# A change to a kernel

A Trainium2 kernel in raw Bass. Each change is traced through the code before it is run; then its result is given, and at the end why.

## The kernel

This version passes the check below. Parts that the changes do not touch are left out, as marked.

~~~python
import concourse.bass as bass
from concourse import mybir
from contextlib import ExitStack
F32 = mybir.dt.float32
I32 = mybir.dt.int32
ALU = mybir.AluOpType
ACT = mybir.ActivationFunctionType
AX = mybir.AxisListType
P = 128
N = 3125
NB = 25
NP = NB * P
D = 256
# ... lines 14 to 18 left out
T = 418
ER = P * T
EF = 8
SF = 4
PAIR = 2 * P
NPR = (E + NB * (PAIR - 1)) // PAIR
GP = 4
GT = 2 * GP
NG = NPR // GP
S = 3
NT = 2 * NPR
# ... lines 30 to 33 left out
assert NPR % (2 * GP) == 0 and NG % S == 1 and NB % U == 0 and T % 22 == 0
def wait(eng, sem, value):
    if isinstance(value, int) and value <= 0:
        return
    eng.wait_ge(sem, value)
    if not isinstance(value, int):
        eng.nop(nofuse=True)
def at(tensor, index):
    if isinstance(index, int):
        return tensor[:, index, :]
    return tensor[:, bass.ds(index, 1), :].rearrange("p a b -> p (a b)")
def spread(ap, axis, count):
    shape = list(ap.shape)
    shape.insert(axis, count)
    return ap.unsqueeze(axis).broadcast_to(shape)
def load_blocks(nc, engine, c, o, first, count):
    _, blocks = nc.values_load_multi_w_load_instructions(
        c.block_i[0:1, o, bass.ds(first + GP, count)], engines=[engine], min_val=0, max_val=NB - 1,
        skip_runtime_bounds_check_because="the table of blocks holds none above NB - 1")
    return blocks
class Stage:
# ... lines 55 to 66 left out
    def sb(self, name, shape, dt=F32):
        return self.stack.enter_context(self.nc.sbuf_tensor(f"{self.name}_{name}", shape, dt))
    def ps(self, name, shape, dt=F32):
        return self.stack.enter_context(self.nc.psum_tensor(f"{self.name}_{name}", shape, dt))
    def sem(self, name):
        self.sems.append(self.stack.enter_context(self.nc.semaphore(f"{self.name}_{name}")))
        return self.sems[-1]
    def block(self):
        return self.stack.enter_context(self.nc.Block())
def constants(nc, c):
    with Stage(nc, "const") as st:
        filled, counted, made = st.sem("filled"), st.sem("counted"), st.sem("made")
        count_i, turns_i = st.sb("count_i", [P, P], I32), st.sb("turns_i", [P, NPR], I32)
        edge_i = st.sb("edge_i", [P, T], I32)
# ... lines 81 to 102 left out
def load_edges(nc, c, a):
    with Stage(nc, "edges") as st:
        ints = [st.sb(f"int{k}", [P, T], I32) for k in range(3)]
# ... lines 106 to 109 left out
        cleared, landed, packed, counted, summed, stored = (
            st.sem(x) for x in ("cleared", "landed", "packed", "counted", "summed", "stored"))
# ... lines 112 to 115 left out
        def _(sp):
            sp.wait_ge(cleared, 1)
            for to, source, w in ((ints[0], a["src"], 1), (ints[1], a["dst"], 1), (ints[2], a["edge_type_3"], 1),
# ... lines 119 to 121 left out
                rows = flat[0:whole * T * w].rearrange("(p t) -> p t", t=T * w)
                rest = flat[whole * T * w:E * w].rearrange("(p t) -> p t", p=1)
                sp.dma_start(to[0:cut, :], rows[0:cut, :]).then_inc(landed, 16)
                sp.dma_start(to[cut:whole, :], rows[cut:whole, :]).then_inc(landed, 16)
# ... lines 126 to 158 left out
def count_pairs(st, c, dve, then):
    size, size_i, nothing = st.sb("size", [P, 2, NB]), st.sb("size_i", [P, 2, NB], I32), st.sb("nil", [P, NB])
# ... lines 161 to 168 left out
def pair_tables(st, c):
# ... lines 170 to 172 left out
    done, tables_ready = st.sem("done"), st.sem("tables_ready")
# ... lines 174 to 196 left out
def fetch_pairs(nc, sp, c, landed):
    K = 8
    with sp.Fori(0, NPR // K) as i:
        _, starts = nc.values_load_multi_w_load_instructions(
            c.start_i[0:1, bass.ds(i * K, K)], engines=[mybir.EngineType.SP], min_val=0, max_val=E,
            skip_runtime_bounds_check_because="the table of starts holds none above E")
        for k in range(K):
            sp.dma_start(c.meta[:, bass.ds((i * K + k) * 2, 2), :].rearrange("p k f -> p (k f)"),
                         c.edge_rows[bass.ds(starts[k], PAIR), :].rearrange("(p k) f -> p (k f)", k=2)
                         ).then_inc(landed, 16)
def rank_sources(nc, c):
    with Stage(nc, "rank") as st:
        key, key_i = st.sb("key", [P, T]), st.sb("key_i", [P, T], I32)
# ... lines 210 to 213 left out
        done, held_ready, above_ready = st.sem("done"), st.sem("held_ready"), st.sem("above_ready")
# ... lines 215 to 252 left out
def scatter_sources(nc, c):
    B = T // 22
    C = 11
    with Stage(nc, "scatter") as st:
        place = [st.sb(f"place{h}", [P, B], I32) for h in range(2)]
        rows = [st.sb(f"rows{h}", [P, B, SF]) for h in range(2)]
        high_i, high, low = st.sb("high_i", [P, 2, T], I32), st.sb("high", [P, 2, T]), st.sb("low", [P, 2, T])
        lows = [st.sb(f"lows{h}", [P, 2, C, P]) for h in range(2)]
        highs = [st.sb(f"highs{h}", [P, 2, C, NB]) for h in range(2)]
        blank = st.sb("blank", [P, NT * SF])
        sums = [st.ps(f"sums{o}", [P, NB]) for o in range(2)]
        degree, seen = st.sb("degree", [P, 2, NB]), st.sb("seen", [P, 2, NB])
        copied, made, blanked = st.sem("copied"), st.sem("made"), st.sem("blanked")
        stored = [st.sem(f"stored{h}") for h in range(2)]
        split, marked, hot, used, summed = (st.sem(x) for x in ("split", "marked", "hot", "used", "summed"))
        safe, rooted, landed = st.sem("safe"), st.sem("rooted"), st.sem("landed")
# ... lines 269 to 279 left out
        def _(pool):
            def scatter(i, h):
# ... lines 282 to 284 left out
                pool.tensor_copy(place[h][:, :], c.place[:, bass.ds(col, B)])
                pool.tensor_copy(rows[h][:, :, :], c.by_source[:, bass.ds(col, B), :]).then_inc(copied, 1)
                wait(pool, copied, i * 2 + h + 1)
                for k in range(B):
                    pool.indirect_dma_start(c.source_rows, bass.IndirectOffsetOnAxis(ap=place[h][:, k:k + 1], axis=0),
                                            rows[h][:, k, :], None).then_inc(stored[h], 16)
# ... lines 291 to 293 left out
            with pool.Fori(1, T // (2 * B)) as i:
# ... lines 295 to 299 left out
        def _(dve):
# ... lines 301 to 313 left out
            with dve.Fori(0, T // (2 * C)) as i:
                for h in range(2):
                    g = i * 2 + h
                    tiles = bass.ds(g * C, C)
# ... lines 318 to 341 left out
        def _(pe):
            for o in (SRC, DST):
                pe.matmul(sums[o][:, :], c.zeros[:, :], c.zeros[:, :NB], start=True, stop=False).then_inc(used, 1)
            with pe.Fori(0, T // (2 * C)) as i:
# ... lines 346 to 355 left out
def load_pairs(nc, c):
    with Stage(nc, "meta") as st:
        rows = st.sb("rows", [P, NT, SF])
        landed, done, shifted = st.sem("landed"), st.sem("done"), st.sem("shifted")
        key = [st.sb(f"key{o}", [P, NT]) for o in range(2)]
        index, edge = st.sb("index", [P, NT]), st.sb("edge", [P, NT])
        other = [st.ps(f"other{k}", [P, NT]) for k in range(2)]
        block = st.block()
        @block.sync
        def _(sp):
            sp.dma_start(rows[:, :, :].rearrange("p (j k) f -> p j (k f)", k=2),
# ... lines 367 to 369 left out
        def _(dve):
# ... lines 371 to 375 left out
            for o, source in ((DST, c.meta), (SRC, rows)):
# ... lines 377 to 382 left out
                then(dve.tensor_scalar(index[:, :], source[:, :, 0], float(NP - 1), None, ALU.min))
                then(dve.tensor_copy(c.index[:, o, :], index[:, :]))
                if o == DST:
                    then(dve.scalar_tensor_tensor(c.typed_index[:, :], c.meta[:, :, 2], float(NP), index[:, :],
                                                  ALU.mult, ALU.add))
            dve.tensor_copy(c.weight[:, :], rows[:, :, 2])
# ... lines 389 to 397 left out
def normalize(nc, c, name, source, target, relu=False, gain=None, bias=None, add_to=None):
    with Stage(nc, name) as st:
# ... lines 400 to 402 left out
        done, safe, rooted, counted = st.sem("done"), st.sem("safe"), st.sem("rooted"), st.sem("counted")
        centered, gained, biased, ended = (st.sem(x) for x in ("centered", "gained", "biased", "ended"))
        block = st.block()
        @block.vector
        def _(dve):
# ... lines 408 to 412 left out
            with dve.Fori(0, NB // U) as i:
# ... lines 414 to 427 left out
            with dve.Fori(0, NB // U) as i:
# ... lines 429 to 431 left out
                for s in range(U):
                    t = i * U + s
                    dve.tensor_scalar(scaled[s][:, :] if own else at(target, t), at(source, t),
                                      mean[:, bass.ds(t, 1)], gap[:, bass.ds(t, 1)], ALU.subtract,
# ... lines 436 to 457 left out
def each_block(eng, body):
    with eng.Fori(0, NB // 2) as i:
# ... lines 460 to 462 left out
def copy_blocks(block, source, here, here_ready, flipped):
    @block.gpsimd
    def _(pool):
# ... lines 466 to 471 left out
        with pool.Fori(1, NB // 2) as i:
# ... lines 473 to 475 left out
def linear(nc, c, name, source, weights, columns, finish, after=None):
    with Stage(nc, name) as st:
        here, here_ready = [st.sb(f"here{s}", [P, D]) for s in range(2)], st.sem("here_ready")
# ... lines 479 to 481 left out
        flipped, turned_ready, product_ready, product_free = (
            st.sem(x) for x in ("flipped", "turned_ready", "product_ready", "product_free"))
        stored = st.sem("stored")
# ... lines 485 to 487 left out
        def _(pe):
# ... lines 489 to 502 left out
            with pe.Fori(0, NB // 2) as i:
# ... lines 504 to 509 left out
        def _(act):
# ... lines 511 to 517 left out
            with act.Fori(1, NB // 2) as i:
# ... lines 519 to 521 left out
        @block.vector
        def _(dve):
            def end(t, s):
                wait(dve, product_ready, t + 1)
                finish(dve, t, s, product[s]).then_inc(product_free, 1)
            each_block(dve, end)
        if after is not None:
            @block.sync
            def _(sp):
                sp.wait_ge(product_free, NB + 2)
                after(sp, stored)
def two_layers(nc, c, name, source, w1, b1, chunks, func, w2, finish):
    with Stage(nc, name) as st:
        here, here_ready = [st.sb(f"here{s}", [P, D]) for s in range(2)], st.sem("here_ready")
        turned = [st.sb(f"turned{s}", [P, 2, P]) for s in range(2)]
        hidden = [st.sb(f"hidden{s}", [P, chunks, P]) for s in range(2)]
        flips = st.ps("flips", [P, 2, P])
        before = [st.ps(f"before{s}", [P, chunks, P]) for s in range(2)]
        product = [st.ps(f"product{s}", [P, D]) for s in range(2)]
        flipped, turned_ready, before_ready, hidden_ready, product_ready, product_free = (
            st.sem(x) for x in ("flipped", "turned_ready", "before_ready", "hidden_ready", "product_ready",
                                "product_free"))
        block = st.block()
        copy_blocks(block, source, here, here_ready, flipped)
        @block.tensor
        def _(pe):
            def flip(t, s):
                wait(pe, here_ready, t + 1)
                wait(pe, turned_ready, t + 1)
                for k in range(2):
                    last = pe.transpose(flips[:, k, :], here[s][:, k * P:(k + 1) * P], c.ident[:, :])
                last.then_inc(flipped, 1)
            def up(t, s):
                wait(pe, turned_ready, t + 2)
                for j in range(chunks):
                    for k in range(2):
                        last = pe.matmul(before[s][:, j, :], w1[:, k, j * P:(j + 1) * P], turned[s][:, k, :],
                                         start=k == 0, stop=k == 1)
                last.then_inc(before_ready, 1)
            def down(t, s):
                wait(pe, hidden_ready, t + 1)
                wait(pe, product_free, t + 1)
                for j in range(chunks):
                    last = pe.matmul(product[s][:, :], hidden[s][:, j, :], w2[:, j, :], start=j == 0,
                                     stop=j == chunks - 1)
                last.then_inc(product_ready, 1)
            pe.sem_inc(product_free, 2)
            pe.sem_inc(turned_ready, 1)
            flip(0, 0)
            up(0, 0)
            with pe.Fori(0, NB // 2) as i:
                flip(i * 2 + 1, 1)
                up(i * 2 + 1, 1)
                down(i * 2, 0)
                flip(i * 2 + 2, 0)
                up(i * 2 + 2, 0)
                down(i * 2 + 1, 1)
            down(NB - 1, 0)
        @block.scalar
        def _(act):
            def turn(t, s):
                wait(act, flipped, t + 1)
                act.activation(turned[s][:, :, :], flips[:, :, :], ACT.Copy).then_inc(turned_ready, 1)
            def through(t, s):
                wait(act, before_ready, t + 1)
                for j in range(chunks):
                    last = act.activation(hidden[s][:, j, :], before[s][:, j, :], func, bias=b1[:, j:j + 1])
                last.then_inc(hidden_ready, 1)
            turn(0, 0)
            with act.Fori(0, NB // 2) as i:
                turn(i * 2 + 1, 1)
                through(i * 2, 0)
                turn(i * 2 + 2, 0)
                through(i * 2 + 1, 1)
            through(NB - 1, 0)
        @block.vector
        def _(dve):
            def end(t, s):
                wait(dve, product_ready, t + 1)
                finish(dve, t, s, product[s]).then_inc(product_free, 1)
# ... lines 602 to 629 stand in the diff
            def hots(n, h):
                for u in range(GT):
                    t = n * GT + u
                    if weighted:
                        last = dve.tensor_scalar(hot[h][:, u, :], c.count[:, :], c.local[:, o, bass.ds(t, 1)],
                                                 c.weight[:, bass.ds(t, 1)], ALU.is_equal, ALU.mult)
                    else:
                        last = dve.tensor_scalar(hot[h][:, u, :], c.count[:, :], c.local[:, o, bass.ds(t, 1)],
                                                 None, ALU.is_equal)
                last.then_inc(hot_ready, 1)
            def adds(n):
                blocks = load_blocks(nc, mybir.EngineType.DVE, c, o, n * GP, GP)
                for q in range(GP):
                    wait(dve, sums_ready, n * GP + q + 1 + 2 * GP)
                    wait(dve, sums_free, n * GP + q + 2)
                    to = at(target, blocks[q])[:, 0:D]
                    dve.tensor_tensor(to, to, sums[q % 2][:, :], ALU.add).then_inc(sums_free, 1)
            hots(0, 0)
            with dve.Fori(0, NG // 2 - 1) as i:
                hots(i * 2 + 1, 1)
                adds(i * 2)
                hots(i * 2 + 2, 0)
                adds(i * 2 + 1)
            hots(NG - 1, 1)
            adds(NG - 2)
            adds(NG - 1)
        @block.tensor
        def _(pe):
            pe.sem_inc(sums_ready, 2 * GP)
            with pe.Fori(0, NG // 2) as i:
# ... lines 660 to 667 stand in the diff
                                             start=k == 0, stop=k == 1)
                        last.then_inc(sums_ready, 1)
def fetch(nc, name, copies):
    with Stage(nc, name) as st:
        landed = st.sem("landed")
        block = st.block()
        @block.sync
        def _(sp):
            for to, source in copies:
                sp.dma_start(to, source).then_inc(landed, 16)
            sp.wait_ge(landed, 16 * len(copies))
def attend(nc, c, name, table, width, values, typed, encode=None):
    index_of = c.typed_index if typed else c.index[:, DST, :]
    with Stage(nc, name) as st:
        index = [st.sb(f"index{s}", [P, GT], I32) for s in range(S)]
        rows = [st.sb(f"rows{s}", [P, GT, width]) for s in range(S)]
        hot = [st.sb(f"hot{s}", [P, GT, P]) for s in range(S)]
        fresh = [st.sb(f"fresh{s}", [P, GT, H]) for s in range(S)]
        turned = [st.sb(f"turned{s}", [P, GT, P]) for s in range(S)]
        score = [st.sb(f"score{s}", [P, GT, H]) for s in range(S)]
        prods = [st.sb(f"prods{k}", [P, 2, D]) for k in range(2)]
        weighted = [st.sb(f"weighted{q}", [P, 2, VC]) for q in range(GP)]
        flat, run = st.sb("flat", [GT * H, 2, P]), st.sb("run", [GT * H, P])
        reach = st.sb("reach", [P, GT, H + 1])
        missing, raised, highest = st.sb("missing", [P, GT]), st.sb("raised", [P, GT, H]), st.sb("highest", [P, GP, H])
        before, shrink = st.sb("before", [P, H]), st.sb("shrink", [P, H])
        below, prob = st.sb("below", [P, GT, H]), st.sb("prob", [P, GT, H])
        flips = st.ps("flips", [P, GT // 2, P])
        held = GP if typed else 2
        query = [st.ps(f"query{k}", [P, 2, D]) for k in range(held)]
        small = st.ps("small", [P, 512])
        sums = [st.ps(f"sums{k}", [P, VC]) for k in range(2)]
        flat_ps = small[0:GT * H, 0:2 * P].rearrange("p (a e) -> p a e", a=2)
        back_ps = small[:, 256:256 + GT * H].rearrange("p (u h) -> p u h", h=H)
        tops_ps = small[:, 320:320 + GT * (H + 1)].rearrange("p (u h) -> p u h", h=H + 1)
        top_ps = small[:, 392:392 + GT * H].rearrange("p (u h) -> p u h", h=H)
        if not typed:
            fields = st.sb("fields", [P, GT * EF])
            fields_t = st.sb("fields_t", [GT * EF, P])
            code = [st.sb(f"code{k}", [P, 2, D]) for k in range(2)]
            ends = st.sb("ends", [P, GT, H])
            extra, code_ps = st.ps("extra", [P, P + GT * H]), st.ps("code_ps", [P, 2, D])
            fields_ps = extra[0:GT * EF, 0:P]
            ends_ps = extra[:, P:P + GT * H].rearrange("p (u h) -> p u h", h=H)
            fields_ready, fields_flipped, fields_turned, coded, code_ready, ends_ready = (
                st.sem(x) for x in ("fields_ready", "fields_flipped", "fields_turned", "coded", "code_ready",
                                    "ends_ready"))
        landed = [st.sem(f"landed{s}") for s in range(S)]
        (copied, hot_ready, flipped, turned_ready, query_ready, multiplied, score_ready, flat_ready,
         flat_copied, run_ready, back_ready, reach_ready, tops_ready, topped, top_ready, below_ready, prob_ready,
         weighted_ready, sums_ready, added, step) = (
            st.sem(x) for x in ("copied", "hot_ready", "flipped", "turned_ready", "query_ready",
                                "multiplied", "score_ready", "flat_ready", "flat_copied", "run_ready", "back_ready",
                                "reach_ready", "tops_ready", "topped", "top_ready", "below_ready", "prob_ready",
                                "weighted_ready", "sums_ready", "added", "step"))
        block = st.block()
        def two(q):
            return slice(2 * q, 2 * q + 2)
        def pipelined(eng, begin, body):
            begin()
            body(0, 0, 0, 2)
            with eng.Fori(0, (NG - S - 1) // S) as i:
                for k in range(1, S + 1):
                    body(i * S + k, k % S, i + k // S, 2)
            for n in range(NG - S, NG):
                body(n, n % S, n // S, min(NG - 1 - n, 2))
        def after(n, s, i):
            return n + 1, (s + 1) % S, i + (s + 1) // S
        @block.gpsimd
        def _(pool):
            def gather(n, s):
                wait(pool, weighted_ready, (n - (S - 1)) * GP)
                pool.tensor_copy(index[s][:, :], index_of[:, bass.ds(n * GT, GT)]).then_inc(copied, 1)
                wait(pool, copied, n + 1)
                for u in range(GT):
                    pool.indirect_dma_start(rows[s][:, u, :], None, table,
                                            bass.IndirectOffsetOnAxis(ap=index[s][:, u:u + 1], axis=0)
                                            ).then_inc(landed[s], 16)
            for n in range(S):
                gather(n, n)
            with pool.Fori(1, NG // S) as i:
                for s in range(S):
                    gather(i * S + s, s)
            for n in range(NG // S * S, NG):
                gather(n, n % S)
            for s in range(S):
                pool.wait_ge(landed[s], 16 * GT * len(range(s, NG, S)))
        @block.vector
        def _(dve):
            def hots(n, s):
                dve.tensor_tensor(hot[s][:, :, :], spread(c.count[:, :], 1, GT),
                                  spread(c.local[:, DST, bass.ds(n * GT, GT)], 2, P), ALU.is_equal)
                dve.tensor_copy(fresh[s][:, :, :], spread(c.fresh[:, bass.ds(n * GT, GT)], 2, H)
                                ).then_inc(hot_ready, 1)
            def product(n, s, i, q):
# ... lines 763 to 765 left out
                if typed:
                    dve.tensor_tensor(prods[q % 2][:, :, :], query[q % held][:, :, :], rows[s][:, two(q), 0:D],
                                      ALU.mult).then_inc(multiplied, 1)
                else:
# ... lines 770 to 772 left out
                    if q == GP - 1:
                        dve.tensor_tensor(ends[:, :, :], ends_ps, rows[s][:, :, VC:VC + H], ALU.add
# ... lines 775 to 790 left out
            def add(n, q, b):
                wait(dve, sums_ready, n * GP + q + 1)
# ... lines 793 to 798 left out
            def keep(n):
                wait(dve, back_ready, n + 1)
                flags = c.last[:, bass.ds(n * GT, GT)]
# ... lines 802 to 811 left out
            def body(n, s, i, more):
# ... lines 813 to 859 left out
                for q in range(GP):
                    dve.tensor_tensor(
                        weighted[q][:, :, :].rearrange("p k (h d) -> p k h d", h=H),
                        rows[s][:, two(q), values:values + VC].rearrange("p k (h d) -> p k h d", h=H),
# ... lines 864 to 882 left out
        def _(act):
# ... lines 884 to 895 left out
            def turn_fields(n):
                if not typed:
                    act.activation(fields[:, :], c.meta[:, bass.ds(n * GT, GT), :].rearrange("p u f -> p (u f)"),
# ... lines 899 to 929 left out
        def _(pe):
            def flip(n, s, half):
                if half == 0:
                    wait(pe, hot_ready, n + 1)
# ... lines 934 to 964 left out
            def total(n, s, q):
# ... lines 966 to 970 left out
                last.then_inc(sums_ready, 1)
# ... lines 972 to 1031 left out
def layer0(nc, c, a):
    with Stage(nc, "L0") as st:
# ... lines 1034 to 1040 left out
        def scale(dve, t, s, product):
            return dve.tensor_scalar(at(c.q, t)[:, 0:D], product[:, :], c.dinv[:, SRC, bass.ds(t, 1)] if not
# ... lines 1043 to 1046 left out
        with Stage(nc, "L0o") as so:
            part, mid = so.sb("part", [P, 2, D]), so.sem("mid")
# ... lines 1049 to 1056 left out
def degree_scale(nc, c, name, o, bias, residual):
    with Stage(nc, name) as st:
        done = st.sem("done")
# ... lines 1060 to 1073 left out
def layer1(nc, c, a):
    with Stage(nc, "L1") as st:
# ... lines 1076 to 1078 left out
        def scale(dve, t, s, product):
            return dve.tensor_scalar(at(c.q, t)[:, 0:D], product[:, :], c.dinv[:, DST, bass.ds(t, 1)] if not
# ... lines 1081 to 1084 left out
def queries_keys_values(nc, c, a, layer, mask):
    types, kinds = a["L2_gnn_W_Q"].shape[1], a["L2_gnn_W_E"].shape[1]
    table = c.kv_rows.rearrange("(y n) w -> n y w", y=kinds)
    parts = 2 + kinds
    with Stage(nc, f"qkv{layer}") as st:
        weights = st.sb("weights", [P, H, parts, HD])
        with Stage(nc, f"fold{layer}") as sf:
# ... lines 1092 to 1094 left out
            landed, scaled, flipped, turned, folded_ready = (
                sf.sem(x) for x in ("landed", "scaled", "flipped", "turned", "folded_ready"))
# ... lines 1097 to 1145 left out
        here_ready, flipped, turned_ready, product_ready, rows_ready, values_ready, ones_ready = (
            st.sem(x) for x in ("here_ready", "flipped", "turned_ready", "product_ready", "rows_ready",
                                "values_ready", "ones_ready"))
        stored = [st.sem(f"stored{s}") for s in range(2)]
        puts = 1 + kinds
        block = st.block()
        def lagged(eng, early, late):
# ... lines 1153 to 1156 left out
            with eng.Fori(2, NB // 2) as i:
# ... lines 1158 to 1170 left out
        def _(dve):
            def part(t, s):
                wait(dve, flipped, t - 1)
                for y in range(types):
                    factor = mask[:, y, bass.ds(t, 1)] if not isinstance(t, int) else mask[:, y, t:t + 1]
# ... lines 1176 to 1228 left out
        def _(sp):
            def put(t, s, i):
                nodes = bass.ds(t * P, P)
                wait(sp, values_ready, t + 1)
                wait(sp, rows_ready, t + 1)
                sp.dma_start(table[nodes, :, 0:D], key_rows[s][:, :, :]).then_inc(stored[s], 16)
                for y in range(kinds):
                    sp.dma_start(c.kv_rows[bass.ds(t * P + y * NP, P), D:D + VC], value_rows[s][:, :]
# ... lines 1237 to 1240 left out
def divide(nc, c, name, floor, finish):
    with Stage(nc, name) as st:
        total = st.sb("total", [P, NB * H])
        done = st.sem("done")
# ... lines 1245 to 1264 left out
def node_masks(nc, c, a, mask):
    with Stage(nc, "types") as st:
        kind_i, kind = st.sb("kind_i", [P, NB], I32), st.sb("kind", [P, NB])
        cleared, landed, made = st.sem("cleared"), st.sem("landed"), st.sem("made")
# ... lines 1269 to 1283 left out
def park(nc, c, name, back):
    with Stage(nc, name) as st:
        moved = st.sem("moved")
# ... lines 1287 to 1292 left out
def layer2(nc, c, a):
    with Stage(nc, "L2") as st:
# ... lines 1295 to 1300 left out
        for l in range(layers):
# ... lines 1302 to 1304 left out
            with Stage(nc, f"L2w{l}") as sw:
                wo, rows = sw.sb("wo", [P, 2, D]), sw.sb("rows", [P, 6, D])
                w1, w2, b1 = sw.sb("w1", [P, 2, 4 * D]), sw.sb("w2", [P, 8, D]), sw.sb("b1", [P, 8])
                part = sw.sb("part", [P, 2, D])
                fetch(nc, f"L2f{l}", [(wo[:, :, :], matrix(a["L2_gnn_Wo"][l])),
# ... lines 1310 to 1312 left out
                      [(rows[:, k, :], row(a[f"L2_gnn_{name}"][l], D)) for k, name in
                       enumerate(("bo", "ln1_g", "ln1_b", "b2", "ln2_g", "ln2_b"))])
                linear(nc, c, f"L2o{l}", c.q, wo, D, add_product(c, rows[:, 0, :], part, sw.sem("mid0")))
                normalize(nc, c, f"L2x{l}", c.h, c.h, gain=rows[:, 1, :], bias=rows[:, 2, :])
                two_layers(nc, c, f"L2m{l}", c.h, w1, b1, 8, ACT.Gelu, w2,
                           add_product(c, rows[:, 3, :], part, sw.sem("mid1")))
                normalize(nc, c, f"L2y{l}", c.h, c.h, gain=rows[:, 4, :], bias=rows[:, 5, :])
        park(nc, c, "L2q", True)
        rows = st.sb("rows", [P, 2, D])
        fetch(nc, "L2g", [(rows[:, 0, :], row(a["L2_gnn_out_g"], D)), (rows[:, 1, :], row(a["L2_gnn_out_b"], D))])
        normalize(nc, c, "L2z", c.h, c.h, gain=rows[:, 0, :], bias=rows[:, 1, :], add_to=c.x)
def layer3(nc, c, a):
    c.q = c.h
    with Stage(nc, "L3") as st:
        w, ends = st.sb("w", [P, 2, D]), st.sb("ends", [P, 2, D])
        part, mid = st.sb("part", [P, 2, 2, D]), st.sem("mid")
# ... lines 1329 to 1347 left out
        def store(sp, stored):
            rows = c.feature_rows.rearrange("(b p) d -> p b d", p=P)
            sp.dma_start(rows[:, :, 0:VC], c.acc[:, :, :]).then_inc(stored, 16)
            sp.dma_start(rows[:, :, VC:VC + H], c.top[:, :, :]).then_inc(stored, 16)
            sp.wait_ge(stored, 32)
        linear(nc, c, "L3p", c.h, w, D, end, after=store)
    with Stage(nc, "L3e") as st:
        encode = st.sb("encode", [GT * EF, GT, D])
        with Stage(nc, "L3c") as so:
            cleared, landed = so.sem("cleared"), so.sem("landed")
# ... lines 1358 to 1378 left out
def program(nc, a, out):
    c = Buffers()
    with ExitStack() as ctx:
        def sb(name, shape, dt=F32):
            return ctx.enter_context(nc.sbuf_tensor(name, shape, dt))
# ... lines 1384 to 1386 left out
        c.block, c.block_i = sb("block", [P, 2, NPR]), sb("block_i", [P, 2, NPR + 3 * GP], I32)
        c.local, c.index = sb("local", [P, 2, NT]), sb("index", [P, 2, NT], I32)
        c.weight, c.typed_index = sb("weight", [P, NT]), sb("typed_index", [P, NT], I32)
        c.last, c.fresh = sb("last", [P, NT]), sb("fresh", [P, NT])
        c.meta = sb("meta", [P, NT, EF])
        c.edge_rows = nc.dram_tensor("edge_rows", [ER, EF], F32, kind="Internal").ap()
        c.source_rows = nc.dram_tensor("source_rows", [NPR * PAIR + ER - E, SF], F32, kind="Internal").ap()
        c.kv_rows = nc.dram_tensor("kv_rows", [3 * NP, D + VC], F32, kind="Internal").ap()
        c.feature_rows = nc.dram_tensor("feature_rows", [NP, VC + H], F32, kind="Internal").ap()
        c.parked = nc.dram_tensor("parked", [NP, D], F32, kind="Internal").ap()
        c.rows256 = nc.dram_tensor("rows256", [NP, D], F32, kind="Internal").ap()
        with ExitStack() as prep:
# ... lines 1399 to 1404 left out
            c.start_i, c.before = psb("start_i", [P, NPR], I32), psb("before", [P, 2, NB + 1])
            c.place, c.by_source = psb("place", [P, T], I32), psb("by_source", [P, T, SF])
# ... lines 1407 to 1420 left out
def load_nodes(nc, c, x):
    with Stage(nc, "load") as st:
        cleared, landed = st.sem("cleared"), st.sem("landed")
# ... lines 1424 to 1434 left out
def store_nodes(nc, c, out):
    with Stage(nc, "store") as st:
        stored = st.sem("stored")
# ... lines 1438 to 1444 left out
def kernel(**inputs):
# ... lines 1446 to 1450 left out
    for name, value in inputs.items():
# ... lines 1452 to 1458 left out
        if name == "node_type_4":
# ... lines 1460 to 1462 left out
            a["node_type_4_rest"] = nc.dram_tensor("rest_in", rest.shape, I32, kind="ExternalInput").ap()
# ... lines 1464 to 1469 left out
~~~

## The check

Each version is built for the chip and then run in the instruction-level simulator with its race detector on. The run must end, and the outputs must be finite and agree with the reference within bounds. A version can fail by a data race, a semaphore race, a deadlock, NaN or inf, wrong values, a read of memory that it has not written, or a refusal by the build. The simulator fills memory that was never written with NaN and refuses most reads of bytes that still belong to an earlier tile. The race detector takes semaphore waits and drains, with what follows from them, as order. Queue order serves between TensorE's matmuls and transposes, except in the row-tile case below; on another engine it does not order a compute instruction's write after an earlier compute instruction's read, whatever the distance. It also counts as data races, when nothing orders them, two engines on one PSUM bank and 32-partition quadrant, reads included; two matmuls from different row tiles of one tiling mode into one bank and quadrant; and two Pool instructions in which different Q7 cores both read or both write the same 16 partitions, the cores being counted from each operand's start partition. A wait on an engine's compute instruction covers its earlier compute instructions. Most reads of SBUF or PSUM bytes last written under another tensor's name are refused, padding included.

## Change 1, to the kernel above

~~~diff
--- before.py
+++ after.py
@@ -602,28 +602,25 @@
             each_block(dve, end)
 def gather_sum(nc, c, name, o, table, target, weighted):
     with Stage(nc, name) as st:
-        index = [st.sb(f"index{h}", [P, GT], I32) for h in range(2)]
         rows = [st.sb(f"rows{h}", [P, GT, D]) for h in range(2)]
         hot = [st.sb(f"hot{h}", [P, GT, P]) for h in range(2)]
         sums = [st.ps(f"sums{s}", [P, D]) for s in range(2)]
-        landed = [st.sem(f"landed{h}") for h in range(2)]
-        copied, hot_ready, sums_ready, sums_free = (
-            st.sem(x) for x in ("copied", "hot_ready", "sums_ready", "sums_free"))
+        landed = [[st.sem(f"landed{h}_{q}") for q in range(GP)] for h in range(2)]
+        hot_ready, sums_ready, sums_free = (st.sem(x) for x in ("hot_ready", "sums_ready", "sums_free"))
         block = st.block()
         @block.gpsimd
         def _(pool):
-            with pool.Fori(0, NG // 2) as i:
-                for h in range(2):
-                    n = i * 2 + h
-                    wait(pool, sums_ready, n * GP + GP)
-                    pool.tensor_copy(index[h][:, :], c.index[:, o, bass.ds(n * GT, GT)]).then_inc(copied, 1)
-                    wait(pool, copied, n + 1)
-                    for u in range(GT):
-                        pool.indirect_dma_start(rows[h][:, u, :], None, table,
-                                                bass.IndirectOffsetOnAxis(ap=index[h][:, u:u + 1], axis=0)
-                                                ).then_inc(landed[h], 16)
+            for n in range(NG):
+                for u in range(GT):
+                    t, q = n * GT + u, u // 2
+                    if u % 2 == 0:
+                        wait(pool, sums_ready, n * GP + q + 1)
+                    pool.indirect_dma_start(rows[n % 2][:, u, :], None, table,
+                                            bass.IndirectOffsetOnAxis(ap=c.index[:, o, t:t + 1], axis=0)
+                                            ).then_inc(landed[n % 2][q], 16)
             for h in range(2):
-                pool.wait_ge(landed[h], 16 * NT // 2)
+                for q in range(GP):
+                    pool.wait_ge(landed[h][q], 16 * NG)
         @block.vector
         def _(dve):
             dve.memset(target[:, :, :], 0.0).then_inc(sums_free, 2)
@@ -660,8 +657,8 @@
                 for h in range(2):
                     n = i * 2 + h
                     wait(pe, hot_ready, n + 1)
-                    wait(pe, landed[h], i * (16 * GT) + 16 * GT)
                     for q in range(GP):
+                        wait(pe, landed[h][q], i * 32 + 32)
                         wait(pe, sums_free, n * GP + q + 1)
                         for k in range(2):
                             last = pe.matmul(sums[q % 2][:, :], hot[h][:, 2 * q + k, :], rows[h][:, 2 * q + k, :],
~~~

### Trace

1. The diff by hunk, all inside `gather_sum`:
 - Allocation: the two `index{h}` tiles [P, GT] I32 go. `landed` turns from two semaphores into a 2 × GP table. `copied` goes.
 - Pool: the `Fori` over NG // 2 becomes a Python loop over `range(NG)`. The `tensor_copy` and its wait on `copied` go. The wait on `sums_ready` moves from once per group to once per pair. The offsets come from `c.index[:, o, t:t+1]`. The increment goes to `landed[n % 2][q]`, and the tail waits cover eight semaphores.
 - PE: the single wait on `landed[h]` per group becomes `wait(pe, landed[h][q], i * 32 + 32)` per pair.

2. Sizes. GP = 4 and GT = 8. `assert NPR % (2 * GP) == 0` makes NG = NPR / 4 even, so `range(NG)` covers exactly the groups that the PE's `Fori(0, NG // 2)` with two halves covers. E is not printed, but with T = 418, E = 53125 gives NPR = 59500 // 256 = 232, NG = 58, NT = 464, and 58 % 3 = 1, which satisfies the assert. Those numbers serve for the hand run; the argument needs only that NG is even.

3. Semaphore arithmetic for `landed`. Group n = 2i + h, pair q issues u = 2q and u = 2q + 1, each with +16, into `landed[h][q]`. After trip i the count is 32(i + 1). PE waits 32 at i = 0, 352 at i = 10, 928 at i = 28. The tail waits 16 * NG = 928 for each of eight semaphores: 29 visits × 32 = 928. Exact.

4. Can one visit's wait be met by partial completions of another visit? The Trainium skill's DMA page warns that two DMAs in flight on one semaphore can fill each other's count. Here two DMAs of one pair share it, but the wait asks for the sum of both, so every engine of both must have posted. The DMAs of visit i + 1 on the same semaphore are issued only after the wait on `sums_ready` for that pair (step 5), which follows the PE matmul that itself waited for 32(i + 1). Increments of different visits therefore never overlap.

5. Write after read on `rows`. PE starts with `pe.sem_inc(sums_ready, 2 * GP)`, so the value is 8, then each pair adds 1 on its k = 1 matmul.
 - n = 0, q = 0..3: waits 1..4, met by the 8.
 - n = 1: waits 5..8, met by the 8.
 - n = 2, q = 0: wait 9 = 8 + pair (0, 0). The DMAs overwrite `rows[0][:, 0, :]` and `rows[0][:, 1, :]`, read by exactly that pair's matmuls (`rows[h][:, 2 * q + k, :]`).
 - n = 2, q = 1: wait 10, pair (0, 1), rows 2 and 3.
 - n = 30, q = 2: wait 123 = 8 + 115; pair 114 counted from 0 is group 28, q = 2. Correct.
 - n = 57, q = 3: wait 232 = 8 + 224, pair 223 = group 55, q = 3. Correct half 1.
 Odd u has no wait of its own, but it follows the even one on the same sequencer and touches row 2q + 1 of the same pair. The increment is attached to the second matmul; the k = 0 matmul before it is covered by that wait.

6. Could a wait on `sums_ready` be met by different increments? All of them come from PE: the initial step of 8, then one per pair in program order, and matmuls complete in order. DVE already waits on `n * GP + q + 1 + 2 * GP`, the values 9 and up that Pool now also uses. No alternative producer exists.

7. Read after write on PE. `wait(pe, hot_ready, n + 1)` stays ahead of the pairs, so all of `hot[h]` for the group is ordered. `landed[h][q]` is waited inside the q loop before both k matmuls, and the value is a register expression, so `wait` adds its `nop(nofuse=True)` as before. The `sums_free` wait that follows is unchanged, so PSUM reuse keeps its order.

8. `hot` reuse by DVE. `hots(i * 2 + 2, 0)` stands after `adds(i * 2)`, whose last wait is for pair (2i, 3). That part does not depend on Pool's order.

9. Deadlock? Pool at n = 2, q = 0 needs pair (0, 0). PE there needs `hot_ready` 1, `landed[0][0]` 32 and `sums_free` 1. `dve.memset(target[:, :, :], 0.0).then_inc(sums_free, 2)` gives 2, enough for q = 0 and 1. q = 2 needs 3, from `adds(0)` after `hots(1, 1)`, which waits for nothing from Pool. `adds(0)` at q = 0 needs `sums_ready` 9, already given. In steady state Pool's per-pair waits are weaker than the old per-group wait, so no cycle is added. At the end Pool needs 232 while PE reaches 240.

10. The removed `tensor_copy`: who orders the direct read of `c.index`? The table is written by `then(dve.tensor_copy(c.index[:, o, :], index[:, :]))` in `load_pairs`, for all NT columns and both o in `((DST, c.meta), (SRC, rows))`. That is an earlier `Stage` with its own block. The old Pool copy had the same cross-stage dependence, now carried by a DMA issued from Pool after the same boundary. The body of `Stage` is left out, and so are the lines where `gather_sum` is called. Nothing inside `gather_sum` writes `c.index`, and the tail waits finish every DMA before the stage ends, so later writers are also behind its completion. `copied` ordered only the private tile, which no longer exists.

11. Is the new offset operand legal? `c.index` is [P, 2, NT] I32; with integer `o` and `t:t+1` it is a [P, 1] view, one int32 per partition, partition step one row of the tensor, address a multiple of 4 bytes. The old `index[h][:, u:u + 1]` was also a column within a wider row. The old copy served a start that depended on a register; `t` is now a Python integer. t runs 0..463, inside NT. The Trainium skill states no extra rule about the row length of an offset table.

12. Resources. Two small SBUF tiles go; semaphores in the stage rise from 6 to 11, and `attend` uses 24 or 30 in its own stage. Names `landed0_0` to `landed1_3` are distinct. DMAs in flight: at most two groups' worth, 16, as before; `attend` allows 24. Pool's stream grows to 464 indirect DMAs and 232 waits on `sums_ready` per call, straight line code with integer waits only.

13. Values. Group n, row u still receives `table[c.index[:, o, n * 8 + u]]`, matching `t = n * GT + u` in `hots`. The sums are the same products in the same order, so the numbers do not move.

14. Weighing. No race, miscount or cycle follows from the printed lines. The riskiest new access is the early overwrite of `rows[n % 2][:, u, :]` while PE still works on later pairs of the same half; `wait(pool, sums_ready, n * GP + q + 1)` closes it. What remains open is how the builder takes an offset column straight out of `c.index`, and the unseen stage boundary. The forecast is that the version should pass.

Verdict before the run: it passes the check (chance of passing: 88 in 100).

### Result

The version passed the check. It also gave the right result on a Trainium2 chip.

## Why change 1 passed

A near version failed with a data race:

~~~text
RaceCondition: Single-core race (core 0)
WRITE(L0s_index0) without proper synchronization with prior op READ(L0s_index0) that updates L0s_landed0_1 to 16, but this WRITE only waited on L0s_landed0_1 >= 0.
Prior Instruction I-1853 :  PL DMACopy out=[dt.float32@L0s_rows0_set+512:[[2048, 128], [1, 256]]] in=[dt.float32@rows256_set:[[256, 3200], [1, 256]], dt.int32@L0s_index0_set+2:[[8, 128], [1, 1]], R[Pool_last_index_1851]] queue=qPoolDynamic mode=Copy oob_is_err=True cce_op=AluOpType.bypass single_packet=False ant_dge_precooked=False  update:S[L0s_landed0_1]+=16
[cut]
~~~

From that version to this one:

~~~diff
--- before.py
+++ after.py
@@ -603,26 +603,20 @@
 def gather_sum(nc, c, name, o, table, target, weighted):
     with Stage(nc, name) as st:
-        index = [st.sb(f"index{h}", [P, GT], I32) for h in range(2)]
         rows = [st.sb(f"rows{h}", [P, GT, D]) for h in range(2)]
         hot = [st.sb(f"hot{h}", [P, GT, P]) for h in range(2)]
         sums = [st.ps(f"sums{s}", [P, D]) for s in range(2)]
         landed = [[st.sem(f"landed{h}_{q}") for q in range(GP)] for h in range(2)]
-        copied, hot_ready, sums_ready, sums_free = (
-            st.sem(x) for x in ("copied", "hot_ready", "sums_ready", "sums_free"))
+        hot_ready, sums_ready, sums_free = (st.sem(x) for x in ("hot_ready", "sums_ready", "sums_free"))
         block = st.block()
         @block.gpsimd
         def _(pool):
-            with pool.Fori(0, NG // 2) as i:
-                for h in range(2):
-                    n = i * 2 + h
-                    wait(pool, sums_ready, n * GP + 1)
-                    pool.tensor_copy(index[h][:, :], c.index[:, o, bass.ds(n * GT, GT)]).then_inc(copied, 1)
-                    wait(pool, copied, n + 1)
-                    for u in range(GT):
-                        if u and u % 2 == 0:
-                            wait(pool, sums_ready, n * GP + u // 2 + 1)
-                        pool.indirect_dma_start(rows[h][:, u, :], None, table,
-                                                bass.IndirectOffsetOnAxis(ap=index[h][:, u:u + 1], axis=0)
-                                                ).then_inc(landed[h][u // 2], 16)
+            for n in range(NG):
+                for u in range(GT):
+                    t, q = n * GT + u, u // 2
+                    if u % 2 == 0:
+                        wait(pool, sums_ready, n * GP + q + 1)
+                    pool.indirect_dma_start(rows[n % 2][:, u, :], None, table,
+                                            bass.IndirectOffsetOnAxis(ap=c.index[:, o, t:t + 1], axis=0)
+                                            ).then_inc(landed[n % 2][q], 16)
             for h in range(2):
                 for q in range(GP):
~~~

Splitting the wait by pair lets Pool start group n + 2 while later pairs of group n may still be in flight. Anything reused per group could then be overwritten too early.

The near version kept such a buffer. At n = 2 it waited for `sums_ready` 9, which is the initial 8 plus pair (0, 0). It then ran `pool.tensor_copy(index[h][:, :], ...)` over all eight columns of `index0`. The value 9 proves only that PE had waited on `landed[0][0]`, so the u = 2 gather could still be reading its offset. The message names this: WRITE(L0s_index0) against DMACopy I-1853, which reads index column 2, fills `rows0+512` and updates `L0s_landed0_1`, waited for only `>= 0`. In the kernel before the change, `wait(pool, sums_ready, n * GP + GP)`, 12 at n = 2, covered all four pairs.

This version has no such tile. `bass.IndirectOffsetOnAxis(ap=c.index[:, o, t:t + 1], axis=0)` reads a table that nothing in `gather_sum` writes. The remaining reuse, rows 2q and 2q + 1, sits behind `n * GP + q + 1`, which covers exactly the pair that last read them. The message shows that, with no drain between, the race detector counts an offset read by a DMA as open until a wait covers that DMA's completion count. The DMA page says that only the full count means the data has landed; it does not treat offset reads separately.

The trace in hindsight. The forecast was right. Steps 5 and 10 decide it: the per-pair wait matches the rows overwritten, and "Nothing inside `gather_sum` writes `c.index`" holds in the printed lines. Recounted: 8 + 115 = 123, 8 + 224 = 232, 32 × 29 = 928, semaphores 6 to 11.

E = 53125 in step 2 is a guess, since its line is left out; the argument needs only even NG. Step 10 rests on the unprinted `Stage` body and call sites. The passing run settles both of step 14's doubts for the simulator, the `c.index` offset column and the stage boundary; the chip run gave the right result too. Step 10 mentions the private tile's removal without showing that keeping it under per-pair waits would race.

To carry over. When a per-group wait before indirect DMAs is split into per-pair waits, check each buffer still refilled per group, the offset tile included, against the DMAs of the later pairs that may still be reading it.
